# A change to a kernel

A Trainium2 kernel in raw Bass. Each change is traced through the code before it is run; then its result is given, and at the end why.

## The inputs

The reference program's inputs, by name, type and shape:

~~~text
x: float32 [4, 512, 512]
ctx_2048: float32 [4, 64, 512]
mask_BxS2_ik0: int32 [4, 64]
mask_BxS2_bf1: bool [4, 64]
L0_xattn_ln1_scale: float32 [512]
L0_xattn_ln1_offset: float32 [512]
L0_xattn_wq1: float32 [512, 2048]
L0_xattn_bq1: float32 [2048]
L0_xattn_wk1: float32 [512, 2048]
L0_xattn_bk1: float32 [2048]
L0_xattn_wv1: float32 [512, 2048]
L0_xattn_bv1: float32 [2048]
L0_xattn_wo1: float32 [2048, 512]
L0_xattn_bo1: float32 [512]
L0_xattn_bias_k1: float32 [1, 1, 16, 128]
L0_xattn_bias_v1: float32 [1, 1, 16, 128]
L0_xattn_ln2_scale: float32 [512]
L0_xattn_ln2_offset: float32 [512]
L0_xattn_wq2: float32 [512, 2048]
L0_xattn_bq2: float32 [2048]
L0_xattn_wk2: float32 [512, 2048]
L0_xattn_bk2: float32 [2048]
L0_xattn_wv2: float32 [512, 2048]
L0_xattn_bv2: float32 [2048]
L0_xattn_wo2: float32 [2048, 512]
L0_xattn_bo2: float32 [512]
L0_xattn_bias_k2: float32 [1, 1, 16, 128]
L0_xattn_bias_v2: float32 [1, 1, 16, 128]
L0_xattn_ln_mlp_scale: float32 [512]
L0_xattn_ln_mlp_offset: float32 [512]
L0_xattn_w_fc1: float32 [512, 2048]
L0_xattn_b_fc1: float32 [2048]
L0_xattn_w_fc2: float32 [2048, 512]
L0_xattn_b_fc2: float32 [512]
L1_xattn_w_q: float32 [512, 512]
L1_xattn_w_k: float32 [512, 512]
L1_xattn_w_v: float32 [512, 512]
L1_xattn_w_o: float32 [512, 512]
L1_xattn_alpha: float32 []
L2_xattn_q_w: float32 [512, 512]
L2_xattn_q_b: float32 [512]
L2_xattn_kv_w: float32 [512, 1024]
L2_xattn_kv_b: float32 [1024]
L2_xattn_out_w: float32 [512, 512]
L2_xattn_out_b: float32 [512]
L2_xattn_postnorm_w: float32 [512]
L2_xattn_mlp_w1: float32 [512, 2048]
L2_xattn_mlp_b1: float32 [2048]
L2_xattn_mlp_w2: float32 [2048, 512]
L2_xattn_mlp_b2: float32 [512]
L3_xattn_ln1_w: float32 [512]
L3_xattn_ln1_b: float32 [512]
L3_xattn_q_w: float32 [512, 512]
L3_xattn_q_b: float32 [512]
L3_xattn_k_w: float32 [512, 512]
L3_xattn_k_b: float32 [512]
L3_xattn_v_w: float32 [512, 512]
L3_xattn_v_b: float32 [512]
L3_xattn_cproj_w: float32 [512, 512]
L3_xattn_cproj_b: float32 [512]
L3_xattn_ln2_w: float32 [512]
L3_xattn_ln2_b: float32 [512]
L3_xattn_fc_w: float32 [512, 2048]
L3_xattn_fc_b: float32 [2048]
L3_xattn_proj_w: float32 [2048, 512]
L3_xattn_proj_b: float32 [512]
~~~

## The kernel

This version passes the check below. Parts that the changes do not touch are left out, as marked.

~~~python
from contextlib import ExitStack
import concourse.bass as bass
from concourse import mybir
F32 = mybir.dt.float32
F32R = mybir.dt.float32r
I32 = mybir.dt.int32
U8 = mybir.dt.uint8
ALU = mybir.AluOpType
ACT = mybir.ActivationFunctionType
AX = mybir.AxisListType
P = 128
B = 4
S = 512
C = 64
D = 512
KT = D // P
TOK = B * S
TILES = TOK // P
TPB = S // P
CTOK = B * C
F = 2048
FB = F // D
H = 16
HK0 = 128
HG = 4
HD = D // H
BLOCKS = {}
def _count_blocks():
    at = 0
# ... lines 30 to 55 left out
class Net:
# ... lines 57 to 60 left out
        self.ident = self.sbuf("ident", [P, P], F32)
        self.columns = self.sbuf("columns", [P, N_COLUMNS], F32)
    def sbuf(self, name, shape, dt, ctx=None):
        return (ctx or self.ctx).enter_context(self.nc.sbuf_tensor(name, shape, dt))
    def psum(self, name, shape, ctx):
        return ctx.enter_context(self.nc.psum_tensor(name, shape, F32))
# ... lines 67 to 73 left out
    def col(self, name, j=0):
        at = COLUMNS[name] + j
        return self.columns[:, at:at + 1]
# ... lines 77 to 85 left out
def load_stage(n):
    nc = n.nc
    with ExitStack() as mem:
# ... lines 89 to 91 left out
        ident_ready, ctx_turned, ctx_ready = n.sem("ident_ready"), n.sem("ctx_turned"), n.sem("ctx_ready")
# ... lines 93 to 117 left out
def normalise_stage(n, tag, src, scale, offset, kind, eps, parts=None, plain=None, first_block=None, src_dram=None, preload=()):
    nc = n.nc
    RING = 2 * KT
    with ExitStack() as mem:
        rows = n.sbuf(f"{tag}_rows", [P, 2, TPB, D], F32, mem)
# ... lines 123 to 126 left out
        inverse = n.sbuf(f"{tag}_inverse", [P, 2, TPB], F32, mem)
# ... lines 128 to 159 left out
        def _(dve):
# ... lines 161 to 166 left out
            def rows_of(c):
                half = c % 2
# ... lines 169 to 187 left out
            def scale_rows(c):
                half = c % 2
# ... lines 190 to 201 left out
            def split(c):
                hi, lo = parts
                for k in range(KT):
                    i = c * KT + k
                    here = slice(c * S, (c + 1) * S)
                    dve.wait_ge(scaled_ready, i + 1)
                    dve.tensor_tensor(lo[:, k, here], scaled[:, i % RING, :], hi[:, k, here].bitcast(F32),
                                      ALU.subtract).then_inc(split_done, 1)
# ... lines 210 to 233 left out
        def _(act):
# ... lines 235 to 237 left out
            def turned_out(c):
                for k in range(KT):
                    i = c * KT + k
                    act.wait_ge(tile_turned, i + 1)
                    here = slice(c * S, (c + 1) * S)
# ... lines 243 to 245 left out
                    for out in outs:
                        last = act.activation(out, turned[:, c % 2, k, :], ACT.Identity,
                                              bias=n.col(offset, k) if offset else 0.0, scale=n.col(scale, k) if scale else 1.0)
# ... lines 249 to 258 left out
def l0_attention_stage(n, tag, norm, blocks, bias_row):
    nc = n.nc
    K1 = C + 1
    W = HG * K1
# ... lines 263 to 265 left out
    with ExitStack() as mem:
        wk, wv, wq, wo = blocks
        biases = n.sbuf(f"{tag}_biases", [P, 5, HG], F32, mem)
        keys = n.sbuf(f"{tag}_keys", [P, HG, CTOK + 1], F32, mem)
        values = n.sbuf(f"{tag}_values", [P, HG, CTOK], F32, mem)
# ... lines 271 to 279 left out
        top = n.sbuf(f"{tag}_top", [P, 2, TPB * HG], F32, mem)
        total = n.sbuf(f"{tag}_total", [P, 2, TPB * HG], F32, mem)
        inverse = n.sbuf(f"{tag}_inverse", [P, 2, TPB * HG], F32, mem)
# ... lines 283 to 329 left out
        def _(pe):
            pe.sem_inc(s["turned_done"], 4)
            pe.sem_inc(s["out_done"], 8)
            def prepare(g):
                i = 0
                def bank():
# ... lines 336 to 434 left out
        def _(act):
# ... lines 436 to 440 left out
            def prepare(g):
                i = 0
                def bank():
# ... lines 444 to 461 left out
                for h in range(HG):
                    rows = slice(h % 2 * C, h % 2 * C + C)
# ... lines 464 to 506 left out
        def _(dve):
            dve.sem_inc(s["logits_read"], 1)
            dve.sem_inc(s["out_added"], 2)
            dve.sem_inc(s["learnt_p_stored"], 16)
            LINKS = 3
            def shift(g, b, between=lambda step: None):
                dve.wait_ge(s["logits_done"], g * B + b + 1)
                flat = soft[:, b % 2, :, :, :].rearrange("p t h c -> p t (h c)")
                add = query_bias[:, b, :, :].rearrange("p h c -> p (h c)").unsqueeze(1).to_broadcast([P, TPB, W])
# ... lines 516 to 518 left out
                rows = soft[:, b % 2, :, :, :].rearrange("p t h c -> p (t h) c")
# ... lines 520 to 524 left out
            def normalise(g, b):
                rows = soft[:, b % 2, :, :, :].rearrange("p t h c -> p (t h) c")
                dve.wait_ge(s["exped"], g * B + b + 1)
                dve.tensor_reduce(total[:, b % 2, :], rows, AX.X, ALU.add).then_inc(s["chain"], 1)
                dve.wait_ge(s["chain"], LINKS * (g * B + b) + 2)
                dve.reciprocal(inverse[:, b % 2, :], total[:, b % 2, :]).then_inc(s["chain"], 1)
                dve.wait_ge(s["chain"], LINKS * (g * B + b) + 3)
                dve.wait_ge(s["turned_done"], 2 * (g * B + b) + 2)
                if b == 0:
                    dve.wait_ge(s["learnt_p_stored"], 16 * g + 16)
                dve.tensor_tensor(learnt_p[:, b * TPB:(b + 1) * TPB, :].rearrange("p t h -> p (t h)"), rows[:, :, C],
                                  inverse[:, b % 2, :], ALU.mult)
                dve.tensor_tensor(probs[:, b % 2, :, :, :].rearrange("p t h c -> p (t h) c"), rows[:, :, 0:C],
                                  inverse[:, b % 2, :].unsqueeze(2).to_broadcast([P, TPB * HG, C]),
                                  ALU.mult).then_inc(s["probs_ready"], 1)
# ... lines 540 to 555 left out
                dve.tensor_tensor(n.x[:, t, :], added[:, t % 2, :], n.x[:, t, :], ALU.add).then_inc(s["out_added"], 1)
# ... lines 557 to 590 left out
            dve.tensor_tensor(learnt_map[AGAIN:STACK, :], learnt_raw[AGAIN:STACK, :], learnt_map[AGAIN:STACK, :].bitcast(F32),
                              ALU.subtract).then_inc(s["learnt_ready"], 1)
            for t in range(TILES):
                add_out(TPB * (H // HG) * B + t, t)
def l1_attention_stage(n, tag, turned_x, weights, preload):
    nc = n.nc
    SCALE = float(D) ** -0.5
    with ExitStack() as mem:
        wk, wv, wq, wo = weights
        alpha = n.sbuf(f"{tag}_alpha", [P, 1], F32, mem)
        keys = n.sbuf(f"{tag}_keys", [P, KT, CTOK], F32, mem)
        values = n.sbuf(f"{tag}_values", [P, KT, CTOK], F32, mem)
# ... lines 603 to 605 left out
        top, total, inverse = (n.sbuf(f"{tag}_{w}", [P, 2, TPB], F32, mem) for w in ("top", "total", "inverse"))
        probs = n.sbuf(f"{tag}_probs", [P, 2, TPB, C], F32, mem)
        probs_T = n.sbuf(f"{tag}_probs_T", [C, 2, S], F32, mem)
        work = n.psum(f"{tag}_work", [P, 2, 512], mem)
# ... lines 610 to 613 left out
        s = {k: n.sem(f"{tag}_{k}") for k in ("prep_done", "prep_out", "logits_done", "chain", "shifted", "exped",
# ... lines 615 to 623 left out
        def _(pe):
            i = 0
            def bank():
# ... lines 627 to 637 left out
            for m in range(KT):
                out = bank()
                for k in range(KT):
                    last = pe.matmul(out[:, 0:CTOK], wq[:, k, m * P:(m + 1) * P], keys[:, k, :], start=k == 0, stop=k == KT - 1)
# ... lines 642 to 644 left out
            for b in range(B):
                out = bank()
                for k in range(KT):
                    last = pe.matmul(out[0:C, :], values[:, k, b * C:(b + 1) * C], wo[:, k, :], start=k == 0, stop=k == KT - 1)
# ... lines 649 to 651 left out
            def logits(b):
# ... lines 653 to 659 left out
                last.then_inc(s["logits_done"], 1)
            logits(0)
            for b in range(B):
# ... lines 663 to 667 left out
                for j in range(TPB):
                    last = pe.transpose(turned[0:C, b % 2, j * P:(j + 1) * P], probs[:, b % 2, j, :], n.ident[:, :])
                last.then_inc(s["turned_done"], 1)
                pe.wait_ge(s["turned_out"], b + 1)
                for j in range(TPB):
                    t = b * TPB + j
                    if t >= 2:
                        pe.wait_ge(s["out_added"], t - 1)
# ... lines 676 to 678 left out
        def _(act):
            act.wait_ge(alpha_loaded, 16)
            for i in range(4 * KT):
                act.wait_ge(s["prep_done"], i + 1)
                if i < 3 * KT:
                    to = (keys, values, key_map)[i // KT]
                    act.copy(to[:, i % KT, :], work[:, i % 2, 0:CTOK]).then_inc(s["prep_out"], 1)
                else:
                    act.activation(value_map[:, i % KT, :], work[0:C, i % 2, :], ACT.Identity, scale=alpha[0:C, :])\
                        .then_inc(s["prep_out"], 1)
            for b in range(B):
                act.wait_ge(s["shifted"], b + 1)
                act.activation(soft[:, b % 2, :, :], soft[:, b % 2, :, :], ACT.Exp, scale=SCALE).then_inc(s["exped"], 1)
# ... lines 692 to 694 left out
                act.copy(probs_T[:, b % 2, :], turned[0:C, b % 2, :]).then_inc(s["turned_out"], 1)
        @block.vector
        def _(dve):
            def softmax(b):
                u = b % 2
                mine = score[:, u, :, b % 2 * C:(b % 2 + 1) * C]
                dve.wait_ge(s["logits_done"], b + 1)
                dve.tensor_reduce(top[:, u, :], mine, AX.X, ALU.max).then_inc(s["chain"], 1)
                dve.wait_ge(s["chain"], 3 * b + 1)
                dve.tensor_tensor(soft[:, u, :, :], mine, top[:, u, :].unsqueeze(2).to_broadcast([P, TPB, C]),
                                  ALU.subtract).then_inc(s["shifted"], 1)
                dve.wait_ge(s["exped"], b + 1)
                dve.tensor_reduce(total[:, u, :], soft[:, u, :, :], AX.X, ALU.add).then_inc(s["chain"], 1)
                dve.wait_ge(s["chain"], 3 * b + 2)
                dve.reciprocal(inverse[:, u, :], total[:, u, :]).then_inc(s["chain"], 1)
                dve.wait_ge(s["chain"], 3 * b + 3)
                if b >= 2:
                    dve.wait_ge(s["turned_done"], b - 1)
                dve.tensor_tensor(probs[:, u, :, :], soft[:, u, :, :], inverse[:, u, :].unsqueeze(2).to_broadcast([P, TPB, C]),
                                  ALU.mult).then_inc(s["probs_ready"], 1)
            softmax(0)
            for b in range(B):
                for j in range(TPB):
                    t = b * TPB + j
                    dve.wait_ge(s["out_done"], t + 1)
                    dve.tensor_tensor(n.x[:, t, :], added[:, t % 2, :], n.x[:, t, :], ALU.add).then_inc(s["out_added"], 1)
                if b + 1 < B:
                    softmax(b + 1)
# ... lines 723 to 729 stand in the diff
    TILES_OF = 4 * TPB
    RING = 3
    ROW, LAST = 96, 99
    INV = 1.0 / HD
    with ExitStack() as mem:
        wq, wk, wv, wo = weights
        bq_scaled = n.sbuf(f"{tag}_bq_scaled", [P, 16], F32, mem)
        bv_row, bo_row = n.sbuf(f"{tag}_bv_row", [P, D], F32, mem), n.sbuf(f"{tag}_bo_row", [P, D], F32, mem)
        keep = n.sbuf(f"{tag}_keep", [1, CTOK], I32, mem)
        mask = n.sbuf(f"{tag}_mask", [1, CTOK], F32R, mem)
# ... lines 740 to 748 stand in the diff
        mixed = n.sbuf(f"{tag}_mixed", [P, GROUPS, S], F32, mem)
# ... lines 750 to 769 stand in the diff
            return g % GROUPS == 1 and g // GROUPS + 1 < B
# ... lines 771 to 779 stand in the diff
            return P if c < CHUNKS - 1 else C
        block = mem.enter_context(nc.Block())
        @block.sync
        def _(sp):
            def load_stack(g):
                a, b, m = g % 2, g // GROUPS, g % GROUPS
                sp.wait_ge(s["parts_ready"], g + 1)
                if g >= 2:
                    sp.wait_ge(s["across_done"], tops_use(g - 1))
                if m < 2:
                    sp.dma_start(k_stack[ROW:ROW + 1, a, :, S:KEYS].bitcast(F32),
                                 mask[:, b * C:(b + 1) * C].bitcast(F32).unsqueeze(1).to_broadcast([1, 4, C])).then_inc(mask_loaded[a], 16)
                for j in range(4):
# ... lines 793 to 800 stand in the diff
            sp.wait_ge(s["setup"], 2)
            sp.wait_ge(s["zeroed"], 5)
            load_stack(0)
            load_stack(1)
            for g in range(ALL):
                b = g // GROUPS
                if g + 2 < ALL:
                    load_stack(g + 2)
                if g % GROUPS == GROUPS - 1:
                    sp.wait_ge(s["out_added"], TPB * (b + 1))
                    sp.dma_start(n.dram["l2_rows"][:, b * TPB:(b + 1) * TPB, :], rows[:, :, :]).then_inc(s["rows_stored"], 16)
            sp.wait_ge(s["rows_stored"], 16 * B)
        @block.gpsimd
        def _(pool):
            pool.tensor_copy(source[:, :, S:KEYS], n.ctx_f[:, :, 0:C]).then_inc(s["ctx_ready"], 1)
            pool.wait_ge(s["ctx_ready"], 1)
            pool.memset(q_stack[ROW:ROW + 1, :, :, :].bitcast(F32), 1.0).then_inc(s["zeroed"], 1)
            pool.memset(k_stack[ROW:P, :, :, :].bitcast(F32), 1.0).then_inc(s["zeroed"], 1)
            pool.wait_ge(s["zeroed"], 2)
            pool.memset(k_stack[ROW:ROW + 1, :, :, :].bitcast(F32), 0.0).then_inc(s["zeroed"], 1)
            pool.wait_ge(s["zeroed"], 3)
            pool.memset(top_parts[:, :, :, :], 0.0).then_inc(s["zeroed"], 1)
            pool.wait_ge(s["zeroed"], 4)
            pool.memset(top_parts[:, :, :, 0:1], 1.0).then_inc(s["zeroed"], 1)
            pool.memset(ones[:, :], 1.0).then_inc(s["ones_ready"], 1)
            pool.wait_ge(s["consts_loaded"], 16 * 3)
            def add_pair(g, pair):
                first = CHUNKS * g + 2 * pair
                pool.wait_ge(s["across_read"], across_use(g, 2 * pair + 1, 3) + 1)
                if g or pair:
                    pool.wait_ge(s["mix_done"], CHUNKS * g + 3 if pair else CHUNKS * g)
                pool.tensor_tensor(paired[:, :, :], weighed[:, first % RING, :, :], weighed[:, (first + 1) % RING, :, :], ALU.add)\
                    .then_inc(s["pair_summed"], 1)
            for g in range(ALL):
# ... lines 835 to 841 stand in the diff
                    if b:
                        pool.wait_ge(s["rows_stored"], 16 * b)
                    for t in range(TPB):
                        pool.tensor_tensor(rows[:, t, :], n.x[:, b * TPB + t, :], bo_row[:, :], ALU.add).then_inc(s["rows_ready"], 1)
# ... lines 846 to 854 stand in the diff
                pe.wait_ge(s["across_read"], use - 1)
                for j in range(TPB):
                    last = pe.transpose(across[:, use % 2, j * P:(j + 1) * P], n.x[:, b * TPB + j, k * P:(k + 1) * P], n.ident[:, :])
                last.then_inc(s["across_done"], 1)
            def project_q(g, blocks=range(KT)):
                m = g % GROUPS
# ... lines 861 to 899 stand in the diff
                j, t, at = i // TPB, i % TPB, TILES_OF * g + i
                if t == 0:
# ... lines 902 to 908 stand in the diff
                        pe.wait_ge(s["values_out"], CHUNKS * (g // GROUPS + 1))
# ... lines 910 to 919 stand in the diff
                if use:
                    pe.wait_ge(s["across_read"], use - 1)
                for t in range(TPB):
                    last = pe.transpose(across[:, use % 2, t * P:(t + 1) * P],
                                        top_parts[:, t, :, :].rearrange("p h c -> p (h c)"), n.ident[:, :])
                last.then_inc(s["across_done"], 1)
            def logits_across(g, c, j):
                use = across_use(g, c, j)
                pe.wait_ge(s["across_read"], use if c == 0 and j == 0 else use - 1)
                pe.matmul(across[0:height(c), use % 2, :], k_stack[0:LAST, g % 2, j, keys_of(c)], q_stack[0:LAST, g % 2, j, :],
                          start=True, stop=True).then_inc(s["across_done"], 1)
            def mix(g, c):
                m, tall = g % GROUPS, height(c)
                if c == 0:
                    pe.wait_ge(s["values_out"], CHUNKS * (g // GROUPS + 1))
                    pe.wait_ge(s["mixed_ready"], g)
                    pe.wait_ge(s["ones_ready"], 1)
                pe.wait_ge(s["across_read"], across_use(g, c, 3) + 1)
                for j in range(4):
                    at = (4 * m + j) * HD
                    last = pe.matmul(gathered[32 * j:32 * j + 32, :], values[0:tall, c, at:at + HD],
# ... lines 941 to 1018 stand in the diff
                for j in range(4):
                    last = act.copy(q_stack[ROW:LAST, g % 2, j, :], across[32 * j:32 * j + LAST - ROW, use % 2, :])
                last.then_inc(s["across_read"], 1)
            def exps(g, c):
                if CHUNKS * g + c >= RING:
                    act.wait_ge(s["mix_done"], CHUNKS * g + c - RING + 1)
                if c == 3 or c == 4:
                    act.wait_ge(s["pair_summed"], 2 * g + 1)
                elif g:
                    act.wait_ge(s["pair_summed"], 2 * g)
                for j in range(4):
                    use = across_use(g, c, j)
# ... lines 1031 to 1089 stand in the diff
            def add_out(b):
# ... lines 1091 to 1114 stand in the diff
def l3_attention_stage(n, tag, norm, weights, bias_row):
    nc = n.nc
    SCALE = float(HD) ** -0.5
    LEAST = -3.4028234663852886e38
    GROUPS, PAIRS = H // 4, H // 2
    PREP = GROUPS + B
    with ExitStack() as mem:
        wq, wk, wv, wo = weights
        bv_row = n.sbuf(f"{tag}_bv_row", [P, D], F32, mem)
        keep_raw = n.sbuf(f"{tag}_keep_raw", [P, CTOK], U8, mem)
        keep = n.sbuf(f"{tag}_keep", [P, CTOK], F32, mem)
        dropped = n.sbuf(f"{tag}_dropped", [P, CTOK], F32, mem)
# ... lines 1127 to 1130 left out
        values = n.sbuf(f"{tag}_values", [P, PAIRS, P], F32, mem)
        queries = n.sbuf(f"{tag}_queries", [P, GROUPS, S], F32, mem)
        probs = n.sbuf(f"{tag}_probs", [P, TPB, H, C], F32, mem)
        top, total, inverse = (n.sbuf(f"{tag}_{w}", [P, TPB, H], F32, mem) for w in ("top", "total", "inverse"))
        probs_T = n.sbuf(f"{tag}_probs_T", [P, PAIRS, S], F32, mem)
        mixed = n.sbuf(f"{tag}_mixed", [P, GROUPS, S], F32, mem)
        rows = n.sbuf(f"{tag}_rows", [P, TPB, D], F32, mem)
        work = n.psum(f"{tag}_work", [P, 2, 512], mem)
        score = n.psum(f"{tag}_score", [P, 2, H * C], mem)
        turned = n.psum(f"{tag}_turned", [P, 2, S], mem)
        s = {k: n.sem(f"{tag}_{k}") for k in (
            "bv_loaded", "keep_loaded", "zeroed", "bias_added", "mask_ready", "prep_done", "prep_read", "least_b_loaded", "values_loaded",
            "rows_loaded", "rows_stored", "work_done", "work_read", "logits_done", "logits_read", "chain", "shifted",
# ... lines 1144 to 1147 left out
        def _(sp):
            sp.dma_start(keep_raw[:, :], n.dram["keep_l3"].to_broadcast([P, CTOK])).then_inc(s["keep_loaded"], 16)
            sp.dma_start(bv_row[:, :], n.row_broadcast(f"{tag}_bv")).then_inc(s["bv_loaded"], 16)
# ... lines 1151 to 1155 left out
            def load_values(b):
                sp.dma_start(values[:, :, :], all_values[:, bass.ds(b, 1), :, :]).then_inc(s["values_loaded"], 16)
            def batch(b, more):
                x_b = n.x[:, bass.ds(sp.snap(b * TPB) if more else b * TPB, TPB), :]
                sp.wait_ge(s["rows_stored"], 16 * b + 16)
                sp.dma_start(rows[:, :, :], x_b).then_inc(s["rows_loaded"], 16)
# ... lines 1162 to 1168 left out
                sp.dma_start(x_b, rows[:, :, :]).then_inc(s["rows_stored"], 16)
# ... lines 1170 to 1176 left out
        def _(pool):
            pool.memset(keys[:, :, :, :, :], 0.0).then_inc(s["zeroed"], 1)
            pool.wait_ge(s["zeroed"], 1)
            pool.memset(all_values[:, :, :, :], 0.0).then_inc(s["zeroed"], 1)
            add_bias(n, pool, bias_row, s["bias_added"])
        @block.tensor
        def _(pe):
            pe.sem_inc(s["projected_done"], TPB)
            i = 0
            for m in range(GROUPS):
                if i >= 2:
                    pe.wait_ge(s["prep_read"], 4 * (i - 1))
                for k in range(KT):
                    last = pe.matmul(work[:, i % 2, 0:CTOK], wk[:, k, m * P:(m + 1) * P], n.ctx_f[:, k, :], start=k == 0, stop=k == KT - 1)
                last.then_inc(s["prep_done"], 1)
                i += 1
            for b in range(B):
                pe.wait_ge(s["prep_read"], 4 * (i - 1) if i - 2 < GROUPS else 4 * GROUPS + 2 * (i - 1 - GROUPS))
                for k in range(KT):
                    last = pe.matmul(work[0:C, i % 2, :], n.ctx_f[:, k, b * C:(b + 1) * C], wv[:, k, :], start=k == 0, stop=k == KT - 1)
# ... lines 1197 to 1208 left out
            def logits(b, t):
# ... lines 1210 to 1215 left out
                last.then_inc(s["logits_done"], 1)
# ... lines 1217 to 1224 left out
            def mix(b, m, at):
                pe.wait_ge(s["turned_out"], b * PAIRS + 2 * m + 4)
                if m == 0:
                    pe.wait_ge(s["values_loaded"], 16 * (b + 1))
                pe.wait_ge(s["work_read"], at + m + 1)
                for half in range(2):
                    last = pe.matmul(work[:, m % 2, :], values[:, 2 * m + half, :], probs_T[:, 2 * m + half, :],
                                     start=half == 0, stop=half == 1)
                last.then_inc(s["work_done"], 1)
# ... lines 1234 to 1298 left out
        def _(dve):
# ... lines 1300 to 1309 left out
            for m in range(GROUPS):
                dve.wait_ge(s["prep_done"], m + 1)
                for j in range(4):
                    mine = slice(32 * j, 32 * j + 32)
# ... lines 1314 to 1317 left out
            for b in range(B):
                dve.wait_ge(s["prep_done"], GROUPS + b + 1)
                for odd in range(2):
                    pick = "p (a c o d) -> p a c o d"
                    out = all_values[odd * C:(odd + 1) * C, b, :, :].rearrange("p (a c) n -> p a (c n)", c=2)
                    source = work[0:C, (GROUPS + b) % 2, :].rearrange(pick, a=4, c=2, o=2)
                    bias = bv_row[0:C, :].rearrange(pick, a=4, c=2, o=2)
# ... lines 1325 to 1343 left out
            def normalise(b, t):
                before = min(3 * t + 2, 3 * TPB - 2)
                dve.wait_ge(s["exped"], b * TPB + t + 1)
                dve.tensor_reduce(total[:, t, :], probs[:, t, :, :], AX.X, ALU.add).then_inc(s["chain"], 1)
                dve.wait_ge(s["chain"], b * LINKS + BEFORE + before + 1)
                dve.reciprocal(inverse[:, t, :], total[:, t, :]).then_inc(s["chain"], 1)
                dve.wait_ge(s["chain"], b * LINKS + BEFORE + before + 2)
                dve.tensor_tensor(probs[:, t, :, :], probs[:, t, :, :], inverse[:, t, :].unsqueeze(2).to_broadcast([P, H, C]),
                                  ALU.mult).then_inc(s["probs_ready"], 1)
            def add(b, t):
# ... lines 1354 to 1370 left out
def mlp_stage(n, tag, scale, offset, row, first, second, bias, activation, kind="layer", eps=1e-5, src_dram=None, out_dram=None):
    nc = n.nc
    with ExitStack() as mem:
# ... lines 1374 to 1380 left out
        rows = n.sbuf(f"{tag}_rows", [P, 2, TPB, D], F32, mem)
# ... lines 1382 to 1384 left out
        second_moment, deviation, inverse = (n.sbuf(f"{tag}_{w}", [P, B, TPB], F32, mem) for w in ("second", "deviation", "inverse"))
# ... lines 1386 to 1535 left out
        def _(dve):
# ... lines 1537 to 1542 left out
            def source(c, j):
# ... lines 1544 to 1569 left out
            def lows(c):
                for k in range(KT):
                    here = slice(c * S, (c + 1) * S)
# ... lines 1573 to 1642 left out
def l0_attention(tag, row):
    def stage(n):
        with ExitStack() as mem:
            norm = n.sbuf(f"{tag}_norm", [P, KT, TOK], F32, mem)
            blocks, preload = weight_buffers(n, tag, ("wk", "wv", "wqT", "wo"), mem)
# ... lines 1648 to 1678 left out
def kernel(**inputs):
# ... lines 1680 to 1683 left out
    def blocks(w):
# ... lines 1685 to 1703 left out
    rows = _np.stack([a[l0 + "bo1"], a[l0 + "bo2"], a[l0 + "b_fc2"], a[l2 + "kv_b"][1::2], a[l2 + "out_b"],
# ... lines 1705 to 1721 left out
~~~

## The check

Each version is built for the chip and then run in the instruction-level simulator with its race detector on. The run must end, and the outputs must be finite and agree with the reference within bounds. A version can fail by a data race, a semaphore race, a deadlock, NaN or inf, wrong values, a read of memory that it has not written, or a refusal by the build. The simulator fills memory that was never written with NaN and refuses most reads of bytes that still belong to an earlier tile. The race detector takes semaphore waits and drains, with what follows from them, as order. Queue order serves between TensorE's matmuls and transposes, except in the row-tile case below; on another engine it does not order a compute instruction's write after an earlier compute instruction's read, whatever the distance. It also counts as data races, when nothing orders them, two engines on one PSUM bank and 32-partition quadrant, reads included; two matmuls from different row tiles of one tiling mode into one bank and quadrant; and two Pool instructions in which different Q7 cores both read or both write the same 16 partitions, the cores being counted from each operand's start partition. A wait on an engine's compute instruction covers its earlier compute instructions. Most reads of SBUF or PSUM bytes last written under another tensor's name are refused, padding included.

## Change 1, to the kernel above

~~~diff
--- before.py
+++ after.py
@@ -723,7 +723,6 @@
 def l2_attention_stage(n, tag, weights):
     nc = n.nc
     KEYS = S + C
-    HALF = KEYS // 2
     CHUNKS = S // P + 1
     GROUPS = H // 4
     ALL = B * GROUPS
@@ -740,9 +739,9 @@
         ones = n.sbuf(f"{tag}_ones", [P, HD], F32, mem)
         rows = n.sbuf(f"{tag}_rows", [P, TPB, D], F32, mem)
         source = n.sbuf(f"{tag}_source", [P, KT, KEYS], F32, mem)
-        projected = n.sbuf(f"{tag}_projected", [P, 2, KEYS], F32, mem)
-        q_parts = n.sbuf(f"{tag}_q_parts", [P, 2, 2, S], F32R, mem)
-        k_parts = n.sbuf(f"{tag}_k_parts", [P, 2, 2, KEYS], F32R, mem)
+        projected = n.sbuf(f"{tag}_projected", [P, 2, 2, KEYS], F32, mem)
+        q_parts = n.sbuf(f"{tag}_q_parts", [P, 2, S], F32R, mem)
+        k_parts = n.sbuf(f"{tag}_k_parts", [P, 2, KEYS], F32R, mem)
         q_stack = n.sbuf(f"{tag}_q_stack", [P, 2, 4, S], F32R, mem)
         k_stack = n.sbuf(f"{tag}_k_stack", [P, 2, 4, KEYS], F32R, mem)
         values = n.sbuf(f"{tag}_values", [P, CHUNKS, D], F32, mem)
@@ -750,20 +749,31 @@
         weighed = n.sbuf(f"{tag}_weighed", [P, RING, 4, S], F32, mem)
         paired = n.sbuf(f"{tag}_paired", [P, 4, S], F32, mem)
         top = n.sbuf(f"{tag}_top", [P, TPB, 4], F32, mem)
+        ctx_top = n.sbuf(f"{tag}_ctx_top", [P, TPB, 4], F32, mem)
         top_parts = n.sbuf(f"{tag}_top_parts", [P, TPB, 4, 32], F32, mem)
         inverse = n.sbuf(f"{tag}_inverse", [P, S], F32, mem)
-        slot = n.psum(f"{tag}_slot", [P, 4, 512], mem)
+        slot = n.psum(f"{tag}_slot", [P, 2, S], mem)
+        ctx_slot = n.psum(f"{tag}_ctx_slot", [P, TPB, P], mem)
+        slot_bank = (slot[:, 0, :], slot[:, 1, :], ctx_slot[:, :, :].rearrange("p t c -> p (t c)"))
+        work = n.psum(f"{tag}_work", [P, 512], mem)
         across = n.psum(f"{tag}_across", [P, 2, S], mem)
         gathered = n.psum(f"{tag}_gathered", [P, S], mem)
         totals = n.psum(f"{tag}_totals", [P, S], mem)
         stack_loaded = [[n.sem(f"{tag}_stack{a}_{j}_loaded") for j in range(4)] for a in range(2)]
         mask_loaded = [n.sem(f"{tag}_mask{a}_loaded") for a in range(2)]
         s = {k: n.sem(f"{tag}_{k}") for k in (
-            "consts_loaded", "setup", "zeroed", "ones_ready", "input_turned", "source_ready", "ctx_ready", "q_done", "k_done", "q_out",
-            "k_out", "parts_high", "parts_ready", "logits_done", "top_ready", "top_high", "top_split", "across_done", "across_read",
+            "consts_loaded", "setup", "zeroed", "ones_ready", "input_turned", "source_ready", "ctx_ready", "q_done", "k0_done", "k1_done", "q_out",
+            "k0_out", "k1_out", "parts_high", "parts_ready", "logits_done", "top_ready", "ctx_logits_done", "ctx_top_ready", "top_whole", "top_high", "top_split", "across_done", "across_read",
             "values_done", "values_out", "mix_done", "inverse_ready", "mixed_ready", "out_done", "out_added", "pair_summed", "rows_ready", "rows_stored")}
-        VALUE_BANK = (1, 0, 2, 3, 1)
-        OUT_BANK = (0, 2, 3, 1)
+        VALUE_BANK = (0, 1, 2, 0, 1)
+        OUT_BANK = (2, 0, 1, 2)
+        EXTRA = (((0, 1, 2, 3), (6, 7, 8, 9), (13, 14, 16, 17)), ((4, 5, 6, 7), (9, 10, 11, 12), (16, 17, 18, 19)))
+        def bank_of(g, piece):
+            if g == 0:
+                return (work[:, :], slot_bank[0], slot_bank[1])[piece]
+            if g == 1:
+                return (slot_bank[2], work[:, :], slot_bank[0])[piece]
+            return work[:, :]
         def loaded(g):
             return 16 * 6 * (g // 2 + 1)
         def turns(g):
@@ -771,9 +781,9 @@
         def tops_use(g):
             return sum(1 + 4 * CHUNKS + (KT if turns(h) else 0) for h in range(g))
         def across_use(g, c, j):
-            return tops_use(g) + 1 + 4 * c + j + (c if turns(g) else 0)
-        def turn_use(g, c):
-            return across_use(g, c, 3) + 1
+            return tops_use(g) + 1 + 4 * c + j + ((KT if c else j) if turns(g) else 0)
+        def turn_use(g, k):
+            return across_use(g, 0, k) + 1
         def keys_of(c):
             return slice(c * P, min((c + 1) * P, KEYS))
         def height(c):
@@ -793,8 +803,8 @@
                     mine = slice(32 * j, 32 * j + 32)
                     for c in range(3):
                         third = slice(32 * c, 32 * c + 32)
-                        sp.dma_start(q_stack[third, a, j, :].bitcast(F32), q_parts[mine, a, c // 2, :].bitcast(F32)).then_inc(stack_loaded[a][j], 16)
-                        sp.dma_start(k_stack[third, a, j, :].bitcast(F32), k_parts[mine, a, c % 2, :].bitcast(F32)).then_inc(stack_loaded[a][j], 16)
+                        sp.dma_start(q_stack[third, a, j, :].bitcast(F32), q_parts[mine, c // 2, :].bitcast(F32)).then_inc(stack_loaded[a][j], 16)
+                        sp.dma_start(k_stack[third, a, j, :].bitcast(F32), k_parts[mine, c % 2, :].bitcast(F32)).then_inc(stack_loaded[a][j], 16)
             sp.dma_start(keep[:, :], n.dram["keep_l2"]).then_inc(s["consts_loaded"], 16)
             sp.dma_start(bv_row[:, :], n.row_broadcast(f"{tag}_bv")).then_inc(s["consts_loaded"], 16)
             sp.dma_start(bo_row[:, :], n.row_broadcast(f"{tag}_bo")).then_inc(s["consts_loaded"], 16)
@@ -835,7 +845,7 @@
                 b = g // GROUPS
                 add_pair(g, 0)
                 if turns(g):
-                    pool.wait_ge(s["k_done"], GROUPS * (b + 1))
+                    pool.wait_ge(s["k1_done"], GROUPS * (b + 1))
                     pool.tensor_copy(source[:, :, S:KEYS], n.ctx_f[:, :, (b + 1) * C:(b + 2) * C]).then_inc(s["ctx_ready"], 1)
                 add_pair(g, 1)
                 if g % GROUPS == 0:
@@ -846,9 +856,9 @@
         @block.tensor
         def _(pe):
             def turn_first():
-                for k in range(KT):
+                for k, bank in enumerate((slot_bank[0], slot_bank[1], slot_bank[2], work[:, :])):
                     for j in range(TPB):
-                        last = pe.transpose(slot[:, k, j * P:(j + 1) * P], n.x[:, j, k * P:(k + 1) * P], n.ident[:, :])
+                        last = pe.transpose(bank[:, j * P:(j + 1) * P], n.x[:, j, k * P:(k + 1) * P], n.ident[:, :])
                     last.then_inc(s["input_turned"], 1)
             def turn_next(g, k):
                 b, use = g // GROUPS + 1, turn_use(g, k)
@@ -861,39 +871,66 @@
                 for k in blocks:
                     if k == 0:
                         if g < GROUPS:
-                            pe.wait_ge(s["source_ready"], 2)
+                            pe.wait_ge(s["source_ready"], KT)
                         else:
                             pe.wait_ge(s["across_read"], turn_use(GROUPS * (g // GROUPS) - 3, KT - 1) + 1)
-                    last = pe.matmul(slot[:, 0, :], wq[:, k, m * P:(m + 1) * P], source[:, k, 0:S], start=k == 0, stop=k == KT - 1)
+                        if g >= 2:
+                            pe.wait_ge(s["k1_out"], g)
+                            pe.wait_ge(s["k0_out"], g)
+                    last = pe.matmul(bank_of(g, 0), wq[:, k, m * P:(m + 1) * P], source[:, k, 0:S], start=k == 0, stop=k == KT - 1)
                     if k == KT - 1:
                         last.then_inc(s["q_done"], 1)
-            def project_k(g):
-                pe.wait_ge(s["ctx_ready"], g // GROUPS + 1)
+            def project_k0(g, blocks=range(KT)):
                 m = g % GROUPS
-                for half in range(2):
+                for k in blocks:
+                    if k == 0:
+                        pe.wait_ge(s["q_out"], 1 if g < 2 else g + 1)
+                    last = pe.matmul(bank_of(g, 1), wk[:, k, m * P:(m + 1) * P], source[:, k, 0:S],
+                                     start=k == 0, stop=k == KT - 1)
+                    if k == KT - 1:
+                        last.then_inc(s["k0_done"], 1)
+            def project_k1(g, blocks=range(KT)):
+                m = g % GROUPS
+                for k in blocks:
+                    if k == 0:
+                        pe.wait_ge(s["ctx_ready"], g // GROUPS + 1)
+                        if g:
+                            pe.wait_ge(s["k0_out"], 1 if g < 2 else g + 1)
+                    last = pe.matmul(bank_of(g, 2)[:, 0:C], wk[:, k, m * P:(m + 1) * P], source[:, k, S:KEYS],
+                                     start=k == 0, stop=k == KT - 1)
+                    if k == KT - 1:
+                        last.then_inc(s["k1_done"], 1)
+            def project_extra(g, step):
+                at_q, at_k0, at_k1 = EXTRA[g >= 3 and turns(g - 3)]
+                if step in at_q:
+                    project_q(g, (at_q.index(step),))
+                if step in at_k0:
+                    project_k0(g, (at_k0.index(step),))
+                if step in at_k1:
+                    project_k1(g, (at_k1.index(step),))
+            def project_values(b):
+                if b:
+                    pe.wait_ge(s["top_ready"], TILES_OF * (GROUPS * b + 1))
+                    pe.wait_ge(s["ctx_top_ready"], 4 * (GROUPS * b + 1))
+                else:
+                    pe.wait_ge(s["k1_out"], 2)
+                    pe.wait_ge(s["q_out"], 2)
+                for c in range(CHUNKS):
+                    if c >= 3:
+                        pe.wait_ge(s["values_out"], CHUNKS * b + c - 2)
                     for k in range(KT):
-                        last = pe.matmul(slot[:, 2 + half, 0:HALF], wk[:, k, m * P:(m + 1) * P],
-                                         source[:, k, half * HALF:(half + 1) * HALF], start=k == 0, stop=k == KT - 1)
-                last.then_inc(s["k_done"], 1)
-            def project_values(b, g):
-                for c in range(CHUNKS):
-                    if c == 1:
-                        pe.wait_ge(s["q_out"], g + 1)
-                    if c == 2:
-                        pe.wait_ge(s["k_out"], g + 1)
-                    if c == 4:
-                        pe.wait_ge(s["values_out"], CHUNKS * b + 1)
-                    for k in range(KT):
-                        last = pe.matmul(slot[0:height(c), VALUE_BANK[c], :], source[:, k, keys_of(c)], wv[:, k, :],
+                        last = pe.matmul(slot_bank[VALUE_BANK[c]][0:height(c), :], source[:, k, keys_of(c)], wv[:, k, :],
                                          start=k == 0, stop=k == KT - 1)
                     last.then_inc(s["values_done"], 1)
             def project_out(b):
                 pe.wait_ge(s["mixed_ready"], GROUPS * (b + 1))
                 for t in range(TPB):
-                    if b + 1 < B:
-                        pe.wait_ge(s["values_out"], CHUNKS * (b + 1) + t + 2)
+                    if b + 1 < B and t < 3:
+                        pe.wait_ge(s["values_out"], CHUNKS * (b + 1) + t + 3)
+                    if t == 3:
+                        pe.wait_ge(s["out_added"], TPB * b + 1)
                     for m in range(GROUPS):
-                        last = pe.matmul(slot[:, OUT_BANK[t], :], mixed[:, m, t * P:(t + 1) * P], wo[:, m, :],
+                        last = pe.matmul(slot_bank[OUT_BANK[t]], mixed[:, m, t * P:(t + 1) * P], wo[:, m, :],
                                          start=m == 0, stop=m == GROUPS - 1)
                     last.then_inc(s["out_done"], 1)
             def logits(g, i):
@@ -902,7 +939,6 @@
                     pe.wait_ge(stack_loaded[g % 2][j], loaded(g))
                 if i == 0:
                     pe.wait_ge(mask_loaded[g % 2], 16 * (g // GROUPS + 1))
-                    pe.wait_ge(s["k_out"], min(g + 2, ALL))
                     if g == 0:
                         pe.wait_ge(s["values_out"], CHUNKS)
                     elif g % GROUPS == 1 and g > 1:
@@ -910,10 +946,14 @@
                         pe.wait_ge(s["out_added"], TPB * (g // GROUPS))
                 if at >= 2:
                     pe.wait_ge(s["top_ready"], at - 1)
-                for half in range(2):
-                    last = pe.matmul(slot[:, 2 * (i % 2) + half, 0:HALF], q_stack[0:ROW + 1, g % 2, j, t * P:(t + 1) * P],
-                                     k_stack[0:ROW + 1, g % 2, j, half * HALF:(half + 1) * HALF], start=True, stop=True)
-                last.then_inc(s["logits_done"], 1)
+                pe.matmul(slot[:, i % 2, :], q_stack[0:ROW + 1, g % 2, j, t * P:(t + 1) * P],
+                          k_stack[0:ROW + 1, g % 2, j, 0:S], start=True, stop=True).then_inc(s["logits_done"], 1)
+                if t == 2:
+                    pe.wait_ge(s["ctx_top_ready"], 4 * g + j)
+                    for u in range(TPB):
+                        last = pe.matmul(ctx_slot[:, u, 0:C], q_stack[0:ROW + 1, g % 2, j, u * P:(u + 1) * P],
+                                         k_stack[0:ROW + 1, g % 2, j, S:KEYS], start=True, stop=True)
+                    last.then_inc(s["ctx_logits_done"], 1)
             def turn_tops(g):
                 use = tops_use(g)
                 pe.wait_ge(s["top_split"], g + 1)
@@ -941,78 +981,82 @@
                               weighed[0:tall, (CHUNKS * g + c) % RING, j, :], start=c == 0, stop=c == CHUNKS - 1)
                     if j == 3 and c in (0, 1, 3):
                         last.then_inc(s["mix_done"], 1)
+                if c == 4:
+                    for j in range(4):
+                        pe.matmul(totals[32 * j:32 * j + 32, :], ones[0:tall, :], weighed[0:tall, (CHUNKS * g + c) % RING, j, :],
+                                  start=False, stop=False)
                 if c in (2, 4):
                     pe.wait_ge(s["pair_summed"], 2 * g + c // 2)
                     for j in range(4):
-                        last = pe.matmul(totals[32 * j:32 * j + 32, :], ones[:, :], paired[:, j, :], start=c == 2, stop=False)
-                    if c == 4:
-                        for j in range(4):
-                            last = pe.matmul(totals[32 * j:32 * j + 32, :], ones[0:tall, :],
-                                             weighed[0:tall, (CHUNKS * g + c) % RING, j, :], start=False, stop=True)
+                        last = pe.matmul(totals[32 * j:32 * j + 32, :], ones[:, :], paired[:, j, :], start=c == 2, stop=c == 4)
                     last.then_inc(s["mix_done"], 1)
             turn_first()
             project_q(0)
-            project_k(0)
-            pe.wait_ge(s["q_out"], 1)
+            project_k0(0)
+            project_k1(0)
             project_q(1)
-            pe.wait_ge(s["k_out"], 1)
-            project_k(1)
-            project_values(0, 1)
+            project_k0(1)
+            project_k1(1)
+            project_values(0)
             for i in range(TILES_OF):
                 logits(0, i)
-            pe.wait_ge(s["top_ready"], TILES_OF)
+                project_extra(2, i)
+            project_extra(2, 16)
+            project_extra(2, 17)
             turn_tops(0)
-            project_q(2)
-            project_k(2)
             for g in range(ALL):
-                m, b = g % GROUPS, g // GROUPS
                 for c in range(TPB):
                     for j in range(4):
                         logits_across(g, c, j)
                         if g + 1 < ALL:
                             logits(g + 1, TPB * c + j)
-                    if turns(g):
-                        turn_next(g, c)
-                    if c:
-                        mix(g, c - 1)
-                if g + 3 < ALL:
-                    pe.wait_ge(s["top_ready"], TILES_OF * (g + 2))
+                        if g + 3 < ALL:
+                            project_extra(g + 3, TPB * c + j)
+                        if turns(g) and c == 0:
+                            turn_next(g, j)
+                    if c == 2:
+                        mix(g, 0)
+                        mix(g, 1)
+                    if c == 3:
+                        mix(g, 2)
                 for j in range(4):
                     logits_across(g, TPB, j)
                     if g + 3 < ALL:
-                        project_q(g + 3, (j,))
+                        project_extra(g + 3, TILES_OF + j)
                 if g + 1 < ALL:
                     turn_tops(g + 1)
-                mix(g, CHUNKS - 2)
-                mix(g, CHUNKS - 1)
-                if g + 3 < ALL:
-                    project_k(g + 3)
-                if m == GROUPS - 1:
-                    if b + 1 < B:
-                        project_values(b + 1, g + 3)
-                    project_out(b)
+                mix(g, 3)
+                mix(g, 4)
+                if g % GROUPS == GROUPS - 1:
+                    if g + 1 < ALL:
+                        project_values(g // GROUPS + 1)
+                    project_out(g // GROUPS)
         @block.scalar
         def _(act):
             act.mul(bq_scaled[:, 0:GROUPS], n.columns[:, COLUMNS[f"{tag}_bq"]:COLUMNS[f"{tag}_bq"] + GROUPS], INV).then_inc(s["setup"], 1)
             act.wait_ge(s["setup"], 2)
             def take_first():
-                for half in range(2):
-                    act.wait_ge(s["input_turned"], 2 * half + 2)
-                    act.copy(source[:, 2 * half:2 * half + 2, 0:S], slot[:, 2 * half:2 * half + 2, :]).then_inc(s["source_ready"], 1)
+                for k, bank in enumerate((slot_bank[0], slot_bank[1], slot_bank[2], work[:, :])):
+                    act.wait_ge(s["input_turned"], k + 1)
+                    act.copy(source[:, k, 0:S], bank).then_inc(s["source_ready"], 1)
             def take_next(g, k):
                 use = turn_use(g, k)
                 act.wait_ge(s["across_done"], use + 1)
                 act.copy(source[:, k, 0:S], across[:, use % 2, :]).then_inc(s["across_read"], 1)
-            def take_projections(g):
-                m = g % GROUPS
+            def take_q(g):
                 act.wait_ge(s["q_done"], g + 1)
-                if g:
-                    act.wait_ge(s["parts_ready"], g)
-                act.activation(projected[:, 0, 0:S], slot[:, 0, :], ACT.Identity, bias=bq_scaled[:, m:m + 1], scale=INV)\
-                    .then_inc(s["q_out"], 1)
-                act.wait_ge(s["k_done"], g + 1)
-                act.activation(projected[:, 1, :].rearrange("p (a k) -> p a k", a=2), slot[:, 2:4, 0:HALF], ACT.Identity,
-                               bias=n.col(f"{tag}_bk", m)).then_inc(s["k_out"], 1)
+                if g >= 2:
+                    act.wait_ge(s["parts_ready"], g - 1)
+                act.activation(projected[:, g % 2, 0, 0:S], bank_of(g, 0), ACT.Identity, bias=bq_scaled[:, g % GROUPS:g % GROUPS + 1],
+                               scale=INV).then_inc(s["q_out"], 1)
+            def take_k0(g):
+                act.wait_ge(s["k0_done"], g + 1)
+                act.activation(projected[:, g % 2, 1, 0:S], bank_of(g, 1), ACT.Identity, bias=n.col(f"{tag}_bk", g % GROUPS))\
+                    .then_inc(s["k0_out"], 1)
+            def take_k1(g):
+                act.wait_ge(s["k1_done"], g + 1)
+                act.activation(projected[:, g % 2, 1, S:KEYS], bank_of(g, 2)[:, 0:C], ACT.Identity, bias=n.col(f"{tag}_bk", g % GROUPS))\
+                    .then_inc(s["k1_out"], 1)
             def take_tops(g):
                 use = tops_use(g)
                 act.wait_ge(s["across_done"], use + 1)
@@ -1031,59 +1075,71 @@
                     act.wait_ge(s["across_done"], use + 1)
                     act.activation(weighed[0:height(c), (CHUNKS * g + c) % RING, j, :], across[0:height(c), use % 2, :], ACT.Exp)\
                         .then_inc(s["across_read"], 1)
+                    if turns(g) and c == 0:
+                        take_next(g, j)
             take_first()
-            take_projections(0)
-            take_projections(1)
+            for g in range(3):
+                take_q(g)
+                take_k0(g)
+                take_k1(g)
             take_tops(0)
-            take_projections(2)
             for g in range(ALL):
                 for c in range(CHUNKS):
                     exps(g, c)
-                    if turns(g) and c < KT:
-                        take_next(g, c)
+                    if g + 3 < ALL and c == (1 if turns(g) else 0):
+                        take_q(g + 3)
+                    if g + 3 < ALL and c == (3 if turns(g) else 2):
+                        take_k0(g + 3)
                 if g + 1 < ALL:
                     take_tops(g + 1)
                 if g + 3 < ALL:
-                    take_projections(g + 3)
+                    take_k1(g + 3)
         @block.vector
         def _(dve):
             dve.wait_ge(s["consts_loaded"], 16 * 3)
             dve.tensor_scalar(mask[:, :], keep[:, :], 0.0, -1e30, ALU.is_equal, ALU.mult).then_inc(s["setup"], 1)
             dve.wait_ge(s["zeroed"], 5)
             def split(g):
-                a = g % 2
-                dve.wait_ge(s["k_out"], g + 1)
-                if g >= 2:
+                q, k = projected[:, g % 2, 0, 0:S], projected[:, g % 2, 1, :]
+                dve.wait_ge(s["k1_out"], g + 1)
+                if g:
                     for j in range(4):
-                        dve.wait_ge(stack_loaded[a][j], loaded(g - 2))
-                dve.tensor_copy(q_parts[:, a, 0, :], projected[:, 0, 0:S])
-                dve.tensor_copy(k_parts[:, a, 0, :], projected[:, 1, :]).then_inc(s["parts_high"], 1)
+                        dve.wait_ge(stack_loaded[(g - 1) % 2][j], loaded(g - 1))
+                dve.tensor_copy(q_parts[:, 0, :], q)
+                dve.tensor_copy(k_parts[:, 0, :], k).then_inc(s["parts_high"], 1)
                 dve.wait_ge(s["parts_high"], g + 1)
-                dve.tensor_tensor(q_parts[:, a, 1, :], projected[:, 0, 0:S], q_parts[:, a, 0, :].bitcast(F32), ALU.subtract)
-                dve.tensor_tensor(k_parts[:, a, 1, :], projected[:, 1, :], k_parts[:, a, 0, :].bitcast(F32), ALU.subtract)\
-                    .then_inc(s["parts_ready"], 1)
+                dve.tensor_tensor(q_parts[:, 1, :], q, q_parts[:, 0, :].bitcast(F32), ALU.subtract)
+                dve.tensor_tensor(k_parts[:, 1, :], k, k_parts[:, 0, :].bitcast(F32), ALU.subtract).then_inc(s["parts_ready"], 1)
             def take_values(b):
                 for c in range(CHUNKS):
                     dve.wait_ge(s["values_done"], CHUNKS * b + c + 1)
-                    dve.tensor_tensor(values[0:height(c), c, :], slot[0:height(c), VALUE_BANK[c], :], bv_row[0:height(c), :], ALU.add)\
+                    dve.tensor_tensor(values[0:height(c), c, :], slot_bank[VALUE_BANK[c]][0:height(c), :], bv_row[0:height(c), :], ALU.add)\
                         .then_inc(s["values_out"], 1)
             def maximum(g, i):
-                at = TILES_OF * g + i
-                dve.wait_ge(s["logits_done"], at + 1)
-                dve.tensor_reduce(top[:, i % TPB, i // TPB:i // TPB + 1], slot[:, 2 * (i % 2):2 * (i % 2) + 2, 0:HALF], AX.XY, ALU.max,
-                                  negate=True).then_inc(s["top_ready"], 1)
+                j, t = i // TPB, i % TPB
+                dve.wait_ge(s["logits_done"], TILES_OF * g + i + 1)
+                dve.tensor_reduce(top[:, t, j:j + 1], slot[:, i % 2, :], AX.X, ALU.max, negate=True).then_inc(s["top_ready"], 1)
+                if t == TPB - 1:
+                    dve.wait_ge(s["ctx_logits_done"], 4 * g + j + 1)
+                    dve.tensor_reduce(ctx_top[:, :, j], ctx_slot[:, :, 0:C], AX.X, ALU.max, negate=True).then_inc(s["ctx_top_ready"], 1)
             def split_tops(g):
                 dve.wait_ge(s["top_ready"], TILES_OF * (g + 1))
+                dve.wait_ge(s["ctx_top_ready"], 4 * (g + 1))
+                dve.tensor_tensor(top[:, :, :], top[:, :, :], ctx_top[:, :, :], ALU.min).then_inc(s["top_whole"], 1)
+                dve.wait_ge(s["top_whole"], g + 1)
                 if g:
                     dve.wait_ge(s["across_done"], tops_use(g - 1) + 1)
                 dve.tensor_copy(top_parts[:, :, :, 1].bitcast(F32R), top[:, :, :]).then_inc(s["top_high"], 1)
                 dve.wait_ge(s["top_high"], g + 1)
                 dve.tensor_tensor(top_parts[:, :, :, 2], top[:, :, :], top_parts[:, :, :, 1], ALU.subtract).then_inc(s["top_split"], 1)
+            def invert(g, quarter):
+                here = slice(quarter * P, (quarter + 1) * P)
+                if quarter == 0:
+                    dve.wait_ge(s["mix_done"], CHUNKS * (g + 1))
+                dve.reciprocal(inverse[:, here], totals[:, here]).then_inc(s["inverse_ready"], 1)
             def normalise(g):
                 m, b = g % GROUPS, g // GROUPS
-                dve.wait_ge(s["mix_done"], CHUNKS * (g + 1))
-                dve.reciprocal(inverse[:, :], totals[:, :]).then_inc(s["inverse_ready"], 1)
-                dve.wait_ge(s["inverse_ready"], g + 1)
+                dve.wait_ge(s["inverse_ready"], 4 * (g + 1))
                 if b and m == 0:
                     dve.wait_ge(s["out_done"], TPB * b)
                 dve.tensor_tensor(mixed[:, m, :], gathered[:, :], inverse[:, :], ALU.mult).then_inc(s["mixed_ready"], 1)
@@ -1091,24 +1147,31 @@
                 dve.wait_ge(s["rows_ready"], TPB * (b + 1))
                 for t in range(TPB):
                     dve.wait_ge(s["out_done"], TPB * b + t + 1)
-                    dve.tensor_tensor(rows[:, t, :], slot[:, OUT_BANK[t], :], rows[:, t, :], ALU.add).then_inc(s["out_added"], 1)
+                    dve.tensor_tensor(rows[:, t, :], slot_bank[OUT_BANK[t]], rows[:, t, :], ALU.add).then_inc(s["out_added"], 1)
             split(0)
             take_values(0)
             split(1)
             for i in range(TILES_OF):
                 maximum(0, i)
             split_tops(0)
-            split(2)
             for g in range(ALL):
                 m, b = g % GROUPS, g // GROUPS
+                late = g % GROUPS != 0
+                for i in range(TILES_OF):
+                    if g + 1 < ALL:
+                        maximum(g + 1, i)
+                    if late and i in (1, 3, 5, 7):
+                        invert(g - 1, i // 2)
+                    if late and i == 9:
+                        normalise(g - 1)
                 if g + 1 < ALL:
-                    for i in range(TILES_OF):
-                        maximum(g + 1, i)
                     split_tops(g + 1)
-                normalise(g)
-                if g + 3 < ALL:
-                    split(g + 3)
+                if g + 2 < ALL:
+                    split(g + 2)
                 if m == GROUPS - 1:
+                    for quarter in range(4):
+                        invert(g, quarter)
+                    normalise(g)
                     if b + 1 < B:
                         take_values(b + 1)
                     add_out(b)
~~~

### Trace

1. Hunks in order.
- HALF goes. `projected` becomes [P,2,2,KEYS]; `q_parts` and `k_parts` lose their parity dimension; `ctx_top` is new.
- PSUM: `slot` goes from 4 banks to 2; `ctx_slot` and `work` take one each. `slot_bank`, `bank_of` and `EXTRA` are new. Semaphores `k0_*`, `k1_*`, `ctx_logits_done`, `ctx_top_ready` and `top_whole` are new.
- `across_use`/`turn_use` are renumbered; DMA sources follow `q_parts`/`k_parts`; Pool waits on `k1_done`.
- PE: `turn_first` banks, projections in three pieces, values/out banks, context logits, totals order, main loop order.
- ACT: `take_first`, `take_q`/`take_k0`/`take_k1`, `take_next` inside `exps`.
- DVE: `split`, `maximum`, `split_tops`, `invert`, `normalise` and the loop.

2. Space. PSUM: 2+1+1+2+1+1 = 8 banks, exactly full and no more. SBUF: `projected` +4608 B, `ctx_top` +64 B, `q_parts` −4096 B, `k_parts` −4608 B, a net drop. No printed line still names HALF, `k_done` or `k_out`. The total number of semaphores is in lines left out.

3. Opening banks. `turn_first` fills slot0, slot1, ctx and work; `project_q(0)` waits `source_ready` 4, so all four are drained.
- q0→work, k0→slot0, k1→slot1; q1→ctx; group 1's k0→work after `q_out` 1; its k1→slot0 after `k0_out` 1.
- `project_values(0)` waits `k1_out` 2 and `q_out` 2, which frees slot0, slot1 and ctx. Chunk 3 (slot0) waits `values_out` 1, chunk 4 (slot1) waits 2. Every reuse has its wait.

4. `work` from group 2 on. q waits `k1_out` g and `k0_out` g; k0 waits `q_out` g+1; k1 waits `k0_out` g+1. Can ACT read the bank while PE writes it? Each piece follows the read of the one before, so no. Steps 0–3, 6–9 and 13,14,16,17 give four blocks each, as do 4–7, 9–12 and 16–19. For group 2, the calls with 16 and 17 complete k1.

5. Logits. `slot[:, i % 2, :]` is rewritten after `top_ready` at−1, so tile at−2 has been read. Context: at t==2, PE waits `ctx_top_ready` 4g+j, satisfied by `maximum` i=4j−1, already fed. Four start=True matmuls share a bank, and the Trainium skill's PSUM page says a start clears bits, not data; each column range is written once, so nothing is lost. DVE reads only 0:C after `ctx_logits_done`. The dropped `k_out` wait guarded projection banks that logits no longer share from group 2's projections on; group 0 waits `values_out` 5, groups 5, 9 and 13 wait `out_added`.

6. `across` numbering. For a turning group, c=0 alternates logits j at base+2j and turn j one later; c≥1 adds KT. PE issues `logits_across`, then `turn_next(g, j)`; ACT does the exp, then `take_next(g, j)`. For c=1, j=0 the use is base+8, right after turn 3 at base+7. `tops_use` counts 1+20+4. Numbers agree.

7. `source`. Do the group-1 turns overwrite rows still wanted? Group 3's projections finish in iteration 0, ahead of the turn transposes whose `across_done` ACT awaits. `project_q(4)` starts at step 4 and waits `turn_use(1, 3) + 1`. The context copy waits `k1_done` 4; `project_values(0)` precedes k1(3) in PE order and PE matmuls complete in order. k1(4) waits `ctx_ready` 2. Closed at both ends.

8. `projected` and the parts. `take_q(g)` waits `parts_ready` g−1, so split(g−2) has read that half; k0 and k1 follow it on ACT. `split` waits `k1_out`, which covers q and k0. The single `q_parts` copy is overwritten only after `stack_loaded[(g - 1) % 2][j]` reaches `loaded(g - 1)`, six DMAs of 16 each. For split(1) that is 96, with `load_stack(0)` needing only `parts_ready` 1, setup and zeroed.

9. Tops. `ctx_top` is [P,4] strided by 4 bytes times 4, from [P,4,64]: shapes match, and all four j are written before the `min`. Both values are negated maxima, so `ALU.min` is correct. `top` is rewritten in place, and the copy waits `top_whole`. Does `maximum(g+1, 0)` overwrite `top` while the subtraction reads it? DVE queue order would not settle that; its `logits_done` wait does, because PE issued that logit after `turn_tops(g)`, which waited `top_split` g+1.

10. Mixing. mix(g,0) and mix(g,1) now come after c==2. `exps` c=3 needs `mix_done` 5g+1 and c=4 needs 5g+2, both issued by then. mix(g,2) needs pair 0, whose inputs are c=0,1. In mix(g,4) the weighed totals move before the paired ones; start remains at c==2, and the increment rides on the last paired matmul, so slot 5g+4 and `paired` stay protected by 5g+5.

11. Delayed normalise: a cycle? mix(g,0) waits `mixed_ready` g. DVE runs normalise(g−1) after `maximum(g+1, 9)`, and PE has issued logits 0–11 by then; i=7 needs the context logits issued at i=6. mix(g−1,4) is in the previous iteration. In iteration 15 no maxima run, but normalise(14) does. No cycle. `inverse` is rewritten after `mix_done` 5(g+1), and mix(g,0) waited for normalise(g−1), so that rewrite is ordered too. `inverse_ready` 4(g+1) covers four quarters; PE touches totals again only after `mixed_ready`.

12. ACT/PE deadlock. Ordinary group: PE k0 at step 6 needs take_q after exps c=0, fed by steps 0–3; k1 at step 13 needs take_k0 after exps c=2, fed through step 11. Turning group: take_q after c=1 needs step 7, whose `logits_across` needs only earlier reads; k1 at step 16 needs take_k0 after exps c=3, whose `mix_done` and pair conditions are issued. Pool's copy waits pair 0 only. split(g+2) needs k1(g+2), taken at the end of ACT iteration g−1. `load_stack(g+2)` then waits the end of group g, before logits(g+2). All advance.

13. Batch end. `project_values(b+1)` waits all 16 tops and four context tops of g+1. Out t=0 (ctx) waits values 3, t=1 (slot0) 4, t=2 (slot1) 5, t=3 `out_added` 4b+1. DVE's normalise, take_values, add_out order supplies each. `values` is overwritten after `mix_done` 5(g+1), which DVE has awaited. normalise(4) waits `out_done` 4 before touching `mixed`. The last batch skips values; its maxima precede `mixed_ready`.

14. Weighing. No fault was met in banks, buffers, counts or wait cycles. The riskiest access is DVE overwriting the now single `q_parts`/`k_parts` while the stack DMAs read; `dve.wait_ge(stack_loaded[(g - 1) % 2][j], loaded(g - 1))` closes it. Residual doubt lies in the unseen semaphore total and build rules. The forecast is a pass.

Verdict before the run: it passes the check (chance of passing: 83 in 100).

### Result

The version passed the check. It also gave the right result on a Trainium2 chip.

## Why change 1 passed

A near version deadlocked:

~~~text
DeadlockException: Deadlock detected!
simulate(): machine quiescent with 21 timeline(s) still parked — deadlock:
  core 0 I-10922: parked on SemWait { wait: SyncWait { sync_type: semaphore, id: 125, ant_name: Some("l2_logits_done"), wait_mode: sem_ge_imm, wait_value: Some(34), wait_reg: None }, receive_overhead_ns: 7 }
  core 0 I-6415: parked on SemWait { wait: SyncWait { sync_type: semaphore, id: 124, ant_name: Some("l2_parts_ready"), wait_mode: sem_ge_imm, wait_value: Some(4), wait_reg: None }, receive_overhead_ns: 0 }
[cut]
~~~

From that version to this one:

~~~diff
--- before.py
+++ after.py
@@ -768,5 +768,5 @@
         VALUE_BANK = (0, 1, 2, 0, 1)
         OUT_BANK = (2, 0, 1, 2)
-        EXTRA_Q, EXTRA_K0, EXTRA_K1 = (0, 1, 2, 3), (6, 7, 8, 9), (13, 14, 16, 17)
+        EXTRA = (((0, 1, 2, 3), (6, 7, 8, 9), (13, 14, 16, 17)), ((4, 5, 6, 7), (9, 10, 11, 12), (16, 17, 18, 19)))
         def bank_of(g, piece):
             if g == 0:
@@ -782,7 +782,7 @@
             return sum(1 + 4 * CHUNKS + (KT if turns(h) else 0) for h in range(g))
         def across_use(g, c, j):
-            return tops_use(g) + 1 + 4 * c + j + (c if turns(g) else 0)
-        def turn_use(g, c):
-            return across_use(g, c, 3) + 1
+            return tops_use(g) + 1 + 4 * c + j + ((KT if c else j) if turns(g) else 0)
+        def turn_use(g, k):
+            return across_use(g, 0, k) + 1
         def keys_of(c):
             return slice(c * P, min((c + 1) * P, KEYS))
@@ -902,10 +902,11 @@
                         last.then_inc(s["k1_done"], 1)
             def project_extra(g, step):
-                if step in EXTRA_Q:
-                    project_q(g, (EXTRA_Q.index(step),))
-                if step in EXTRA_K0:
-                    project_k0(g, (EXTRA_K0.index(step),))
-                if step in EXTRA_K1:
-                    project_k1(g, (EXTRA_K1.index(step),))
+                at_q, at_k0, at_k1 = EXTRA[g >= 3 and turns(g - 3)]
+                if step in at_q:
+                    project_q(g, (at_q.index(step),))
+                if step in at_k0:
+                    project_k0(g, (at_k0.index(step),))
+                if step in at_k1:
+                    project_k1(g, (at_k1.index(step),))
             def project_values(b):
                 if b:
@@ -1012,6 +1013,6 @@
                         if g + 3 < ALL:
                             project_extra(g + 3, TPB * c + j)
-                    if turns(g):
-                        turn_next(g, c)
+                        if turns(g) and c == 0:
+                            turn_next(g, j)
                     if c == 2:
                         mix(g, 0)
@@ -1075,4 +1076,6 @@
                     act.activation(weighed[0:height(c), (CHUNKS * g + c) % RING, j, :], across[0:height(c), use % 2, :], ACT.Exp)\
                         .then_inc(s["across_read"], 1)
+                    if turns(g) and c == 0:
+                        take_next(g, j)
             take_first()
             for g in range(3):
@@ -1084,9 +1087,7 @@
                 for c in range(CHUNKS):
                     exps(g, c)
-                    if turns(g) and c < KT:
-                        take_next(g, c)
-                    if g + 3 < ALL and c == 0:
+                    if g + 3 < ALL and c == (1 if turns(g) else 0):
                         take_q(g + 3)
-                    if g + 3 < ALL and c == 2:
+                    if g + 3 < ALL and c == (3 if turns(g) else 2):
                         take_k0(g + 3)
                 if g + 1 < ALL:
~~~

The place most easily broken is the query projection of group 4, the first group of the second batch. `project_q(4)` waits `turn_use(1, 3) + 1` reads of `across`: PE may not project the next batch until ACT has drained the last turn transpose, which PE itself must issue first. The rule is in the code: PE runs in order, so a wait on its own later instruction never ends.

In the near version `EXTRA_Q` began at step 0, while `turn_next(g, c)` put transpose 3 after step 15. In iteration 1 PE issued `logits(2, 0)`, count 33, then stopped at `project_q(4)`. DVE's `maximum(2, 1)` needs 16·2+2 = 34, which is the printed `l2_logits_done` wait. `l2_parts_ready` 4 is likely `load_stack(3)`, since `split(3)` follows those maxima. The stuck PE wait lies in the cut part, but the counts fit.

Here `turn_next(g, j)` runs at steps 0–3 of chunk 0, `exps` calls `take_next(g, j)` in the same order, `across_use` is renumbered to match, and the second `EXTRA` row starts queries at step 4. ACT moves too: queries end at step 7, so `take_q` follows chunk 1; k0 ends at step 12, so `take_k0` follows chunk 3. Taken after chunk 0, `take_q` would hold back the chunk 1 reads that PE needs (not run).

The trace in hindsight. Steps 6, 7 and 12 decided it together: step 6 places the turns beside chunk 0, step 7 has `project_q(4)` "starts at step 4 and waits", and step 12 fits ACT's takes to the PE steps. Recounted: turn 3 is base+7, chunk 1 starts at base+8, and a turning group uses 25.

No conclusion above is false, but two clauses say too much. Step 12's "Pool's copy waits pair 0 only" leaves out the copy's wait on `k1_done`, which step 7 gives and which group 3's projection has already met. Step 11's `normalise(g−1)` after `maximum(g+1, 9)` holds only where `late` is true; for groups 4, 8 and 12 it runs at the end of the iteration before, which is earlier still. Step 14 named the single `q_parts`/`k_parts` as the riskiest access; the self-wait shown by the near version was closed in the steps but not ranked. Step 2 left the semaphore total to unseen lines; the pass settles that the build accepts it.

To carry over. When projection work is spread into earlier steps of an in-order engine's loop, check for each wait that the same engine has already issued whatever the awaited increment depends on, and that the draining engine takes results in that order.
